# A change to a kernel

A Trainium2 kernel in raw Bass. Each change is traced through the code before it is run; then its result is given, and at the end why.

## The inputs

From the reference program:

~~~python
kernel_name = 'mk_gnn_resnorm_d2_gnn_r32_673f43'
_drawn_inputs = setup_inputs
def setup_inputs(seed: int=0):
    np.random.seed(seed)
    _w = jnp.asarray
    def _rec_inputs():
        import jax
        import jax.numpy as jnp
        _gk = jax.random.key(seed)
        x = 0.5001 + 0.2887 * jax.random.normal(jax.random.fold_in(_gk, 1), (3125, 128), jnp.float32)
        _s = jax.random.randint(jax.random.fold_in(_gk, 2), (50000,), 0, 3125, jnp.int32)
        _d = jax.random.randint(jax.random.fold_in(_gk, 3), (50000,), 0, 3125, jnp.int32)
        _loop = jnp.arange(3125, dtype=jnp.int32)
        src = jnp.concatenate([_s, _d, _loop])
        dst = jnp.concatenate([_d, _s, _loop])
        _o = jnp.argsort(dst, stable=True)
        src = src[_o]
        dst = dst[_o]
        edge_type_9 = jax.random.randint(jax.random.fold_in(_gk, 12), (103125,), 0, 9, jnp.int32)
        return (x, src, dst, edge_type_9)
    x, src, dst, edge_type_9 = _rec_inputs()
    def _L0_gnn_setup():
        import jax, jax.numpy as jnp
        import numpy as np
        N_NODES = 50000
        HIDDEN = 128
        N_REL = 9
        N_LAYERS = 3
        N_EDGES = 18750
        key = jax.random.key(seed)
        k1, k2, k3, k4, k5 = jax.random.split(key, 5)
        edge_index = jax.random.randint(k1, (2, N_EDGES), 0, N_NODES, dtype=jnp.int64 if jax.config.jax_enable_x64 else jnp.int32)
        edge_type = jax.random.randint(k2, (N_EDGES,), 0, N_REL, dtype=edge_index.dtype)
        embeddings = jax.random.uniform(k3, (N_NODES, HIDDEN), dtype=jnp.float32)
        weights = jax.random.uniform(k4, (N_LAYERS, N_REL, HIDDEN, HIDDEN), dtype=jnp.float32)
        biases = jax.random.uniform(k5, (N_LAYERS, N_REL, HIDDEN), dtype=jnp.float32)
        return {'edge_index': edge_index, 'edge_type': edge_type, 'embeddings': embeddings, 'weights': weights, 'biases': biases}
    _L0_gnn_all = _L0_gnn_setup()
    _L0_gnn_in = {k: v for k, v in _L0_gnn_all.items() if k in ('weights', 'biases')}
    del _L0_gnn_all
    def _L1_gnn_setup():
        import jax, jax.numpy as jnp
        import numpy as np
        N_NODES = 1250
        N_EDGES = 20000
        D_FEAT = 128
        key = jax.random.key(seed)
        k1, k2, k3, k4 = jax.random.split(key, 4)
        x = jax.random.normal(k1, (N_NODES, D_FEAT), dtype=jnp.float32)
        beta = jax.random.uniform(k2, (1,), dtype=jnp.float32)
        row = jax.random.randint(k3, (N_EDGES,), 0, N_NODES)
        col = (row + 1 + jax.random.randint(k4, (N_EDGES,), 0, N_NODES - 1)) % N_NODES
        edge_index = jnp.stack([row, col]).astype(jnp.int64)
        return {'x': x, 'beta': beta, 'edge_index': edge_index}
    _L1_gnn_all = _L1_gnn_setup()
    _L1_gnn_in = {k: v for k, v in _L1_gnn_all.items() if k in ('beta',)}
    del _L1_gnn_all
    return {'x': x, 'src': src, 'dst': dst, 'edge_type_9': edge_type_9, 'L0_gnn_weights': _L0_gnn_in['weights'], 'L0_gnn_biases': _L0_gnn_in['biases'], 'L1_gnn_beta': _L1_gnn_in['beta']}
def setup_inputs(seed=0):
    import zlib
    import numpy as np
    out = dict(_drawn_inputs(seed))
    spreads = {}
    factors = {}
    for name, (base, spread) in spreads.items():
        noise = np.random.default_rng([zlib.crc32(name.encode()), seed]).standard_normal(out[name].shape)
        drawn = base * np.exp(spread * noise) if base else spread * noise
        out[name] = jnp.asarray(drawn.astype(out[name].dtype))
    for name, factor in factors.items():
        out[name] = (out[name] * factor).astype(out[name].dtype)
    return out
~~~

## The kernel

This version passes the check below. Parts that the changes do not touch are left out, as marked.

~~~python
from contextlib import ExitStack
import concourse.bass as bass
from concourse import mybir
F32 = mybir.dt.float32
BF16 = mybir.dt.bfloat16
I32 = mybir.dt.int32
I16 = mybir.dt.int16
ALU = mybir.AluOpType
ACT = mybir.ActivationFunctionType
AX = mybir.AxisListType
P = 128
U = 8
HALF = 4
G = 2
RING = 24
BIG = 1.0e30
EPS = 1e-05
NO_ROW = 999
def gnn_program(nc, x, src, dst, edge_type, weights, biases, beta, out):
    N, D = x.shape
    E = src.shape[0]
    L, R = weights.shape[0], weights.shape[1]
    NB = -(-N // P)
    NP = NB * P
    LAST = N - (NB - 1) * P
    RF = R * D
    ET = -(-E // (P * U)) * U
    FULL = E // ET
    REST = E - FULL * ET
    assert D == P and FULL == P - 1 and G == 2
    NK = NB + 1
    PAD_ROW = NB * P
    GP = G * P
    NT = -(-(E + NB * (GP - 1)) // GP * G // U) * U
    NG = NT // G
    TW = NT + RING
    SLACK = P * ET - E
    assert (E + NB * (GP - 1)) // GP * G <= NT and NT + G * -(-SLACK // GP) <= TW
    SG = HALF // G
    SR = RING // HALF
    NS = NT // HALF
    LEAD = NS % SR + SR
    GP2 = SG * GP
    assert SG == 2 and RING % HALF == 0 and NT % HALF == 0 and SR % 2 == 0 and LEAD % 2 == 0
    PAYS = 4
    HL = 2 * D + 4
    G3 = 3 * D
    XC = RF // G3
    XB = 5
    XU = 5
    assert NB % XU == 0 and RF % G3 == 0
    table = nc.dram_tensor("sorted_edges", (P * TW, PAYS), I32, kind="Internal").ap()
    xt = nc.dram_tensor("x_of_type", (R * NP, D), F32, kind="Internal").ap()
    yt = nc.dram_tensor("attended_rows", (NP, HL), F32, kind="Internal").ap()
    with ExitStack() as ctx:
        def sb(name, shape, dt=F32):
            return ctx.enter_context(nc.sbuf_tensor(name, shape, dt))
        def sem(name):
            return ctx.enter_context(nc.semaphore(name))
# ... lines 60 to 65 left out
        maskb = sb("maskb", [P, P], BF16)
        zerob = sb("zerob", [P, 512], BF16)
        iota_r = sb("iota_r", [P, P])
        srt = sb("srt", [P, TW, PAYS], I32)
        rowf = sb("rowf", [P, TW])
        blk = sb("blk", [P, TW])
        iota_g = sb("iota_g", [P, NG])
        fresh = sb("fresh", [P, NG])
        hist = sb("hist", [P, NG + 1])
        blkc = sb("blkc", [P, NG], I32)
        blka = sb("blka", [P, NG], I32)
        betab = sb("betab", [P, 1])
        idx = sb("idx", [P, RING], I32)
        oh = sb("oh", [P, U, P])
        sm = sb("sm", [P, 12, NK])
        smi = sb("smi", [P, 2, NK], I32)
        wide = sb("wide", [P, TW], I32)
        nodes_i = wide[:, :]
        REGION = 27 * 1024
        region = sb("region", [P, REGION])
        used = [0]
        def part(words, dt=F32):
            a = region[:, used[0]:used[0] + words]
            used[0] += words
            assert used[0] <= REGION, used[0]
            return a if dt == F32 else a.bitcast(dt)
        eq = part(NK * ET // 2, BF16).rearrange("p (b t) -> p b t", b=NK)
        cum = part(NK * ET // 2, I16).rearrange("p (b t) -> p b t", b=NK)
        pay = part(ET * (PAYS + 1), I32).rearrange("p (t w) -> p t w", w=PAYS + 1)
        sring = part(U * (PAYS + 1), I32).rearrange("p (t w) -> p t w", w=PAYS + 1)
        keyb = part(ET // 2, BF16)
        pos = part(ET)
        posi = part(ET, I32)
        tmp, tmpi = blk[:, 0:ET], nodes_i[:, 0:ET]
        srci, dsti, typei = (hT[:, n * ET:(n + 1) * ET].bitcast(I32) for n in range(3))
        used[0] = 0
        grow = part(U * D).rearrange("p (u d) -> p u d", u=U)
        hblk = part(XU * P).rearrange("p (u d) -> p u d", u=XU)
        xst = part(XU * RF).rearrange("p (u w) -> p u w", u=XU)
        used[0] = 0
# ... lines 106 to 125 left out
        ps = ctx.enter_context(nc.psum_tensor("ps", [P, 8, 512], F32))
# ... lines 127 to 129 left out
        s_pool = sem("s_pool")
        s_d = sem("s_d")
        s_a = sem("s_a")
        s_t = sem("s_t")
        s_fill = sem("s_fill")
        s_sidx = sem("s_sidx")
        s_scat = [sem(f"s_scat{u}") for u in range(U)]
        s_srt = sem("s_srt")
        s_hb = sem("s_hb")
        s_xm = sem("s_xm")
        s_xe = sem("s_xe")
        s_xd = [sem(f"s_xd{u}") for u in range(XU)]
        s_idx = sem("s_idx")
# ... lines 143 to 162 left out
        marks = {}
        block = ctx.enter_context(nc.Block())
        def block_of(eng, offsets, k, most):
            return nc.values_load_multi_w_load_instructions(
                offsets[0:1, bass.ds(k * SG, SG)], engines=[eng.engine], min_val=0, max_val=most)[1]
        def reg_wait(eng, s, value):
            eng.wait_ge(s, value)
            eng.nop(nofuse=True)
        @block.vector
        def _(dve):
            steps = [0]
            def step(ins, mark=None):
                steps[0] += 1
                ins.then_inc(s_d, 1)
                dve.wait_ge(s_d, steps[0])
                if mark:
                    marks[mark] = steps[0]
            dve.sem_inc(s_used, U)
            dve.sem_inc(s_pv, SR)
            dve.sem_inc(s_xe, XB)
            dve.sem_inc(s_xm, XU * XC)
            nc_ = dve
            step(nc_.memset(srci, PAD_ROW))
            step(nc_.memset(dsti, 0))
            step(nc_.memset(typei, 0), "cleared")
            nc_.memset(zerob[:, :], 0.0)
            step(nc_.memset(srt[:, :, :], 0))
            step(nc_.memset(srt[:, :, 2:3], NO_ROW), "filler")
            dve.wait_ge(s_edges, 96)
            step(nc_.tensor_scalar(tmpi, srci, 7, None, ALU.arith_shift_right))
            step(nc_.tensor_copy(keyb, tmpi))
            step(nc_.tensor_scalar(posi, tmpi, float(NB - 1), -float(P), ALU.min, ALU.mult))
            step(nc_.tensor_tensor(pay[:, :, 2:3].rearrange("p t w -> p (t w)"), srci, posi, ALU.add))
            step(nc_.tensor_copy(pay[:, :, 1:2].rearrange("p t w -> p (t w)"), dsti))
            step(nc_.memset(pay[:, :, 3:4], 0))
            step(nc_.scalar_tensor_tensor(out=pay[:, :, 0:1].rearrange("p t w -> p (t w)"), in0=typei,
                                          scalar=float(NP), in1=dsti, op0=ALU.mult, op1=ALU.add))
            for b in range(NK):
                ins = nc_.tensor_scalar(eq[:, b, :], keyb, float(b), None, ALU.is_equal)
            step(ins)
# ... lines 203 to 212 left out
            step(nc_.tensor_copy(tot, ps[:, 1, 0:NK]), "totals")
# ... lines 214 to 221 left out
            step(nc_.tensor_tensor(off, off, prev, ALU.subtract))
            step(nc_.tensor_scalar(off, off, -1.0, None, ALU.add))
            step(nc_.memset(pos, 0.0))
            for b in range(NK):
                step(nc_.scalar_tensor_tensor(out=tmp, in0=cum[:, b, :], scalar=off[:, b:b + 1],
                                              in1=eq[:, b, :], op0=ALU.add, op1=ALU.mult))
                step(nc_.tensor_tensor(pos, pos, tmp, ALU.add))
            step(nc_.tensor_copy(posi, pos))
            step(nc_.tensor_scalar(tmpi, posi, P - 1, None, ALU.bitwise_and))
            step(nc_.tensor_scalar(posi, posi, 7, None, ALU.arith_shift_right))
            step(nc_.scalar_tensor_tensor(out=pay[:, :, 4:5].rearrange("p t w -> p (t w)"), in0=tmpi,
                                          scalar=float(TW), in1=posi, op0=ALU.mult, op1=ALU.add))
            for h in range(2):
                nc_.tensor_copy(sring[:, h * HALF:(h + 1) * HALF, :],
                                pay[:, h * HALF:(h + 1) * HALF, :]).then_inc(s_sidx, 1)
            with dve.Fori(0, ET // U - 1) as i:
                for h in range(2):
                    for u in range(h * HALF, (h + 1) * HALF):
                        dve.wait_ge(s_scat[u], i * 16 + 16)
                    dve.nop(nofuse=True)
                    nc_.tensor_copy(sring[:, h * HALF:(h + 1) * HALF, :],
                                    pay[:, bass.ds(i * U + (U + h * HALF), HALF), :]).then_inc(s_sidx, 1)
            dve.wait_ge(s_pool, 9)
            bg = blk[:, 0:NG]
            step(nc_.memset(bg, 0.0))
            step(nc_.tensor_scalar(te, te, 1.0 / G, None, ALU.mult))
            for b in range(NB - 1):
                step(nc_.scalar_tensor_tensor(out=bg, in0=iota_g[:, :], scalar=te[:, b:b + 1],
                                              in1=bg, op0=ALU.is_ge, op1=ALU.add))
            nc_.tensor_scalar(blkc[:, :], bg, float(P), None, ALU.mult)
            nc_.tensor_scalar(blka[:, :], bg, float(D + 1), None, ALU.mult)
            nc_.memset(hist[:, 0:1], BIG)
            step(nc_.tensor_tensor(fresh[:, 1:NG], bg[:, 1:NG], bg[:, 0:NG - 1], ALU.not_equal))
            nc_.memset(fresh[:, 0:1], BIG)
            step(nc_.tensor_scalar(fresh[:, 1:NG], fresh[:, 1:NG], 2 * BIG, -BIG, ALU.mult, ALU.add))
            dve.wait_ge(s_srt, 16)
            step(nc_.tensor_copy(rowf[:, :], srt[:, :, 2]))
            def put_idx(word, lo, h):
                nc_.tensor_copy(idx[:, h * HALF:(h + 1) * HALF],
                                srt[:, bass.ds(lo, HALF), word]).then_inc(s_idx, 1)
            for l in range(L):
                if l == 0:
                    for b in range(0, NB, 4):
# ... lines 265 to 275 left out
                def take_x(i, first):
                    for u in range(XU):
                        if not first:
                            reg_wait(dve, s_xd[u], i * 16 + 16 * (NB // XU) * l)
                        for c in range(XC):
                            dve.wait_ge(s_xm, i * (XU * XC) + (XU * XC + NB * XC * l + u * XC + c + 1))
                            nc_.tensor_tensor(xst[:, u, c * G3:(c + 1) * G3], ps[:, (u * XC + c) % XB, 0:G3],
                                              bias[:, l * RF + c * G3:l * RF + (c + 1) * G3],
                                              ALU.add).then_inc(s_xe, 1)
                if l:
                    for u in range(XU):
                        dve.wait_ge(s_xd[u], 16 * (NB // XU) * l)
                take_x(0, True)
                with dve.Fori(1, NB // XU) as i:
                    take_x(i, False)
                put_idx(0, 0, 0)
                put_idx(0, HALF, 1)
                with dve.Fori(0, NT // U) as i:
                    for u in range(U):
                        dve.wait_ge(s_used, i * U + (NT * l + u + 1))
                        nc_.tensor_scalar(oh[:, u, :], iota_r[:, :], rowf[:, bass.ds(i * U + u, 1)], None,
                                          ALU.is_equal).then_inc(s_oh, 1)
                        if u % HALF == HALF - 1:
                            reg_wait(dve, s_used, i * U + (U + NT * l + u + 1))
                            put_idx(0, i * U + (U - HALF + u + 1), u // HALF)
            dve.wait_ge(s_used, U + NT * L)
            for c in range(7):
                n = min(512, NP - 512 * c)
                ins = nc_.tensor_copy(hT[:, 512 * c:512 * c + n], ps[:, c, 0:n])
            step(ins, "sums")
            def layer_norm(z, y):
                for b in range(NB):
                    ins = nc_.bn_stats(stats[:, b, :], z[:, b, :])
# ... lines 309 to 350 left out
                                        None, ALU.mult)
            step(ins, "turned")
            for q in range(4):
                put_idx(1, q * HALF, q)
            def attend_step(k, j, on):
                s = j % 2
                later = k is not j
# ... lines 358 to 377 left out
                if 0 in on:
# ... lines 379 to 389 left out
                    if later or j >= 2:
                        dve.wait_ge(s_sl, k - 1)
                    reg_wait(dve, s_od, k + 1)
                    nc_.tensor_tensor(dif[:, s, :], new, old[:, s, :], ALU.subtract).then_inc(s_df, 1)
                    if later or j >= 2:
                        reg_wait(dve, s_tr, k - 1)
                    put_idx(1, k * HALF + 4 * HALF, (j + 4) % SR)
            for k in range(LEAD):
                attend_step(k, k, [t for t in (0, 4) if k >= t])
            with dve.Fori(0, (NS - LEAD) // SR) as i:
# ... lines 400 to 438 left out
        def _(sp):
            sp.wait_ge(s_d, marks["cleared"])
            for a, t in ((src, srci), (dst, dsti), (edge_type, typei)):
                sp.dma_start(t[0:FULL, :], a[0:FULL * ET].rearrange("(p t) -> p t", t=ET)).then_inc(s_edges, 16)
                sp.dma_start(t[FULL:P, 0:REST], a[FULL * ET:E].rearrange("(p t) -> p t", p=1)).then_inc(s_edges, 16)
            sp.dma_start(nodes[:, 0:NB - 1, :],
                         x[0:(NB - 1) * P, :].rearrange("(b p) d -> p b d", p=P)).then_inc(s_const, 16)
            sp.dma_start(nodes[0:LAST, NB - 1, :], x[(NB - 1) * P:N, :]).then_inc(s_const, 16)
            sp.dma_start(nodes[LAST:P, NB - 1, :], x[0:P - LAST, :]).then_inc(s_const, 16)
            sp.dma_start(wsb[:, :, :], weights.rearrange("l r e f -> e (l r) f")).then_inc(s_const, 16)
            sp.dma_start(bias[:, :], biases.rearrange("l r f -> (l r f)").partition_broadcast(P)).then_inc(s_const, 16)
            sp.dma_start(betab[:, :], beta.partition_broadcast(P)).then_inc(s_const, 16)
            sp.wait_ge(s_d, marks["filler"])
            sp.dma_start(table.rearrange("(p t) w -> p (t w)", p=P),
                         srt[:, :, :].rearrange("p t w -> p (t w)")).then_inc(s_fill, 16)
            for u in range(U):
                sp.wait_ge(s_scat[u], 16 * (ET // U))
            sp.dma_start(srt[:, :, :].rearrange("p t w -> p (t w)"),
                         table.rearrange("(p t) w -> p (t w)", p=P)).then_inc(s_srt, 16)
            xv = xt.rearrange("(r n) d -> n r d", r=R)
            for l in range(L):
                with sp.Fori(0, NB // XU) as i:
                    for u in range(XU):
                        sp.wait_ge(s_xe, i * (XU * XC) + (XB + NB * XC * l + (u + 1) * XC))
                        sp.dma_start(xv[bass.ds(i * (XU * P) + u * P, P), :, :],
                                     xst[:, u, :].rearrange("p (r d) -> p r d", r=R)).then_inc(s_xd[u], 16)
            sp.wait_ge(s_d, marks["rows"])
            sp.dma_start(yt.rearrange("(b p) w -> p b w", p=P), rows).then_inc(s_yt, 16)
            sp.wait_ge(s_d, marks["result"])
            sp.dma_start(out[0:(NB - 1) * P, :].rearrange("(b p) d -> p b d", p=P),
                         fin[:, 0:NB - 1, :]).then_inc(s_out, 16)
            sp.dma_start(out[(NB - 1) * P:N, :], fin[0:LAST, NB - 1, :]).then_inc(s_out, 16)
            sp.wait_ge(s_out, 32)
        @block.gpsimd
        def _(pool):
            nc_ = pool
            nc_.memset(ident[:, :], 0.0).then_inc(s_pool, 1)
            nc_.memset(ltri, 1.0).then_inc(s_pool, 1)
            nc_.memset(ones, 1.0).then_inc(s_pool, 1)
            nc_.iota(iota_r[:, :], pattern=[[1, P]], base=0, channel_multiplier=0,
                     allow_small_or_imprecise_dtypes=True).then_inc(s_pool, 1)
            nc_.iota(iota_g[:, :], pattern=[[1, NG]], base=0, channel_multiplier=0,
                     allow_small_or_imprecise_dtypes=True).then_inc(s_pool, 1)
            pool.wait_ge(s_pool, 5)
            nc_.affine_select(out=ident[:, :], in_=ident[:, :], compare_op=ALU.not_equal, fill=1.0, base=0,
                              pattern=[[-1, P]], channel_multiplier=1).then_inc(s_pool, 1)
            nc_.affine_select(out=ltri, in_=ltri, compare_op=ALU.is_gt, fill=0.0, base=0,
                              pattern=[[1, P]], channel_multiplier=-1).then_inc(s_pool, 1)
            pool.wait_ge(s_pool, 7)
            nc_.tensor_copy(identb[:, :], ident[:, :]).then_inc(s_pool, 1)
            nc_.tensor_scalar(maskb[:, :], ident[:, :], -BIG, None, ALU.mult).then_inc(s_pool, 1)
            pool.wait_ge(s_fill, 16)
            with pool.Fori(0, ET // U) as i:
                for u in range(U):
                    if u % HALF == 0:
                        reg_wait(pool, s_sidx, i * 2 + (u // HALF + 1))
                    pool.indirect_dma_start(
                        out=table, out_offset=bass.IndirectOffsetOnAxis(ap=sring[:, u, 4:5], axis=0),
                        in_=sring[:, u, 0:PAYS], in_offset=None).then_inc(s_scat[u], 16)
            def gather(source, to, slot):
                pool.indirect_dma_start(
                    out=to[:, slot, :], out_offset=None, in_=source,
                    in_offset=bass.IndirectOffsetOnAxis(ap=idx[:, slot:slot + 1], axis=0),
                ).then_inc(s_g[slot], 16)
            for l in range(L):
                for u in range(XU):
                    pool.wait_ge(s_xd[u], 16 * (NB // XU) * (l + 1))
                with pool.Fori(0, NT // U) as i:
                    for u in range(U):
                        if u % HALF == 0:
                            pool.wait_ge(s_idx, i * (U // HALF) + (l * (NT // HALF + 2) + u // HALF + 1))
                            reg_wait(pool, s_used, i * U + (NT * l + u + HALF))
                        gather(xt, grow, u)
            pool.wait_ge(s_yt, 16)
            for q in range(LEAD):
                pool.wait_ge(s_idx, L * (NT // HALF + 2) + q + 1)
                pool.wait_ge(s_pv, q + 1)
                for u in range(HALF):
                    gather(yt, gat, (q * HALF + u) % RING)
            with pool.Fori(0, (NS - LEAD) // SR) as i:
                for q in range(LEAD, LEAD + SR):
                    pool.wait_ge(s_idx, i * SR + (L * (NT // HALF + 2) + q + 1))
                    reg_wait(pool, s_pv, i * SR + (q + 1))
                    for u in range(HALF):
                        gather(yt, gat, (q * HALF + u) % RING)
        @block.tensor
        def _(pe):
            pe.wait_ge(s_pool, 8)
            pe.wait_ge(s_d, marks["counts"])
            pe.matmul(ps[:, 0, 0:NK], ltri, sm[:, 1, :], start=True, stop=True).then_inc(s_t, 1)
            pe.matmul(ps[:, 1, 0:NK], ones, sm[:, 1, :], start=True, stop=True).then_inc(s_t, 1)
            def turn(source):
                for b in range(NB):
                    mm = pe.transpose(ps[:, b // 4, (b % 4) * P:(b % 4 + 1) * P], source(b), ident[:, :])
                    if b % 4 == 3 or b == NB - 1:
                        mm.then_inc(s_t, 1)
            pe.wait_ge(s_const, 96)
            pe.wait_ge(s_d, marks["totals"])
            turn(lambda b: nodes[:, b, :])
            for l in range(L):
                pe.wait_ge(s_d, marks[f"features{l}"])
                with pe.Fori(0, NB // XU) as i:
                    for u in range(XU):
                        pe.wait_ge(s_hb, i * XU + (NB * l + u + 1))
                        for c in range(XC):
                            q = u * XC + c
                            pe.wait_ge(s_xe, i * (XU * XC) + (NB * XC * l + q + 1))
                            pe.matmul(ps[:, q % XB, 0:G3], hblk[:, u, :],
                                      wsb[:, l * R + 3 * c:l * R + 3 * c + 3, :].rearrange("p r d -> p (r d)"),
                                      start=True, stop=True).then_inc(s_xm, 1)
                pe.wait_ge(s_xe, XB + NB * XC * (l + 1))
                for c in range(7):
                    pe.matmul(ps[:, c, :], zerob[:, 0:P], zerob[:, :], start=True, stop=False,
                              skip_group_check=True)
                with pe.Fori(0, NT // U) as i:
                    for u in range(U):
                        if u % HALF == 0:
                            bs = block_of(pe, blkc, i * (U // HALF) + u // HALF, (NB - 1) * P)
                        pe.wait_ge(s_g[u], i * 16 + 16 * (NT // U * l + 1))
                        pe.wait_ge(s_oh, i * U + (NT * l + u + 1))
                        pe.matmul(agg[:, bass.ds(bs[u % HALF // G], P)], grow[:, u, :], oh[:, u, :], start=False,
                                  stop=False, skip_group_check=True).then_inc(s_used, 1)
# ... lines 561 to 621 left out
        def _(act):
            for l in range(L):
                act.wait_ge(s_d, marks[f"features{l}"])
                with act.Fori(0, NB // XU) as i:
                    for u in range(XU):
                        reg_wait(act, s_xm, i * (XU * XC) + (NB * XC * l + (u + 1) * XC))
                        act.copy(hblk[:, u, :], hT[:, bass.ds(i * (XU * P) + u * P, P)]).then_inc(s_hb, 1)
            act.wait_ge(s_d, marks["var0"])
            act.activation(mv[:, :, 1], mv[:, :, 1], ACT.Sqrt).then_inc(s_a, 1)
            act.wait_ge(s_d, marks["squares"])
            act.activation(sm[:, 10, 0:NB], sm[:, 9, 0:NB], ACT.Sqrt).then_inc(s_a, 1)
            act.wait_ge(s_d, marks["turned"])
            def attend_step(k, j, on):
                s = j % 2
                later = k is not j
                if 0 in on:
                    bs = block_of(act, blkc, k, (NB - 1) * P)
                    if later or j >= 2:
                        reg_wait(act, s_sc, k - 1)
                    for g in range(SG):
                        ins = act.copy(yb[:, s, g * P:(g + 1) * P], hT[:, bass.ds(bs[g], P)])
                    ins.then_inc(s_yb, 1)
                    act.wait_ge(s_tr, k + 1)
                    act.activation(gt[:, s, :], ps[:, s, :], ACT.Copy).then_inc(s_gt, 1)
                if 2 in on:
                    v = k - 2
                    act.wait_ge(s_pt, v + 1)
                    if later or j >= 4:
                        act.wait_ge(s_pv, v + (SR - 1))
                    act.activation(pt[:, s, :], ps[:, 4 + s, :], ACT.Copy).then_inc(s_pc, 1)
                if 1 in on:
                    v = k - 1
                    if later or j >= 3:
                        act.wait_ge(s_pt, v - 1)
                    reg_wait(act, s_nm, v + 1)
                    for g in range(SG):
                        ins = act.activation(pr[:, 1 - s, g * GP:(g + 1) * GP],
                                             ps[:, 3 - s, g * GP:(g + 1) * GP], ACT.Exp,
                                             bias=hist[:, bass.ds(v * SG + (g + 1), 1)])
                    ins.then_inc(s_ex, 1)
                    if later or j >= SR + 1:
                        act.wait_ge(s_ac, v * SG - (SR - 1) * SG)
                    act.wait_ge(s_df, v + 1)
                    act.activation(scl[:, (j - 1) % SR, :], dif[:, 1 - s, :], ACT.Exp).then_inc(s_sl, 1)
            for k in range(LEAD):
                attend_step(k, k, [t for t in (0, 1, 2) if k >= t])
            with act.Fori(0, (NS - LEAD) // SR) as i:
                for j in range(LEAD, LEAD + SR):
                    attend_step(i * SR + j, j, [0, 1, 2])
            for k in range(NS, NS + 2):
                attend_step(k, k - NS + LEAD + 2 * SR, [t for t in (1, 2) if k - t < NS])
            act.wait_ge(s_d, marks["weights"])
            act.activation(fold[:, 1:3, :], fold[:, 1:3, :], ACT.Exp).then_inc(s_a, 1)
            act.wait_ge(s_d, marks["var2"])
            act.activation(mv[:, :, 1], mv[:, :, 1], ACT.Sqrt).then_inc(s_a, 1)
_INS = ['x', 'src', 'dst', 'edge_type_9', 'L0_gnn_weights', 'L0_gnn_biases', 'L1_gnn_beta']
def kernel(**inputs):
# ... lines 679 to 684 left out
    for name in _INS:
        a = _np.ascontiguousarray(inputs[name])
        arrays[f"in_{name}_dram"] = a
        args.append(nc.dram_tensor(f"in_{name}_dram", a.shape, _mybir.dt.from_np(a.dtype), kind="ExternalInput").ap())
    n, d = inputs['x'].shape
    args.append(nc.dram_tensor("out_0_dram", (n, d), _mybir.dt.float32, kind="ExternalOutput").ap())
# ... lines 691 to 694 left out
~~~

## The check

Each version is built for the chip and then run in the instruction-level simulator with its race detector on. The run must end, and the outputs must be finite and agree with the reference within bounds. A version can fail by a data race, a semaphore race, a deadlock, NaN or inf, wrong values, a read of memory that it has not written, or a refusal by the build. The simulator fills memory that was never written with NaN and refuses most reads of bytes that still belong to an earlier tile.

## Change 1, to the kernel above

~~~diff
--- before.py
+++ after.py
@@ -3,6 +3,7 @@
 from concourse import mybir
 F32 = mybir.dt.float32
 BF16 = mybir.dt.bfloat16
+F16 = mybir.dt.float16
 I32 = mybir.dt.int32
 I16 = mybir.dt.int16
 ALU = mybir.AluOpType
@@ -15,7 +16,10 @@
 RING = 24
 BIG = 1.0e30
 EPS = 1e-05
-NO_ROW = 999
+SCAT = 16
+KR = 4
+ROW_BIT = 15
+DIGIT = 11
 def gnn_program(nc, x, src, dst, edge_type, weights, biases, beta, out):
     N, D = x.shape
     E = src.shape[0]
@@ -42,14 +46,21 @@
     LEAD = NS % SR + SR
     GP2 = SG * GP
     assert SG == 2 and RING % HALF == 0 and NT % HALF == 0 and SR % 2 == 0 and LEAD % 2 == 0
-    PAYS = 4
+    CP = ET // 2 // SCAT * SCAT
+    EP = ET - CP
+    HW = NT // 2
+    BLOCK_SHIFT = 10
+    BLOCK_MUL = -(-(1 << BLOCK_SHIFT) // NB)
+    assert CP <= REST and EP % U == 0 and U == 2 * KR and HW <= 512 and NT <= 1 << DIGIT
+    assert R * NP < 1 << ROW_BIT and ROW_BIT + 7 <= 2 * DIGIT
+    assert all(b * BLOCK_MUL >> BLOCK_SHIFT == b // NB for b in range(R * NB))
     HL = 2 * D + 4
     G3 = 3 * D
     XC = RF // G3
     XB = 5
     XU = 5
     assert NB % XU == 0 and RF % G3 == 0
-    table = nc.dram_tensor("sorted_edges", (P * TW, PAYS), I32, kind="Internal").ap()
+    table = nc.dram_tensor("scattered_edges", (P * NT, 1), I32, kind="Internal").ap()
     xt = nc.dram_tensor("x_of_type", (R * NP, D), F32, kind="Internal").ap()
     yt = nc.dram_tensor("attended_rows", (NP, HL), F32, kind="Internal").ap()
     with ExitStack() as ctx:
@@ -66,7 +77,9 @@
         maskb = sb("maskb", [P, P], BF16)
         zerob = sb("zerob", [P, 512], BF16)
         iota_r = sb("iota_r", [P, P])
-        srt = sb("srt", [P, TW, PAYS], I32)
+        tab = sb("tab", [P, NT], I32)
+        gix = sb("gix", [P, TW], I32)
+        nix = sb("nix", [P, TW], I32)
         rowf = sb("rowf", [P, TW])
         blk = sb("blk", [P, TW])
         iota_g = sb("iota_g", [P, NG])
@@ -79,8 +92,7 @@
         oh = sb("oh", [P, U, P])
         sm = sb("sm", [P, 12, NK])
         smi = sb("smi", [P, 2, NK], I32)
-        wide = sb("wide", [P, TW], I32)
-        nodes_i = wide[:, :]
+        wide = sb("wide", [P, TW])
         REGION = 27 * 1024
         region = sb("region", [P, REGION])
         used = [0]
@@ -91,12 +103,21 @@
             return a if dt == F32 else a.bitcast(dt)
         eq = part(NK * ET // 2, BF16).rearrange("p (b t) -> p b t", b=NK)
         cum = part(NK * ET // 2, I16).rearrange("p (b t) -> p b t", b=NK)
-        pay = part(ET * (PAYS + 1), I32).rearrange("p (t w) -> p t w", w=PAYS + 1)
-        sring = part(U * (PAYS + 1), I32).rearrange("p (t w) -> p t w", w=PAYS + 1)
+        pay = part(CP * 2, I32).rearrange("p (t w) -> p t w", w=2)
+        sring = part(SCAT * 2, I32).rearrange("p (t w) -> p t w", w=2)
         keyb = part(ET // 2, BF16)
         pos = part(ET)
         posi = part(ET, I32)
-        tmp, tmpi = blk[:, 0:ET], nodes_i[:, 0:ET]
+        word = part(ET, I32)
+        iota_s = part(NT // 2, F16)
+        used[0] = NK * ET // 2
+        cols = part((EP + KR) * 4)
+        few = part(2 * KR * 4).rearrange("p (h w) -> p h w", h=2)
+        oh_q = part(KR * P, F16).rearrange("p (u d q) -> p u d q", u=KR, d=2)
+        oh_s = part(KR * NT // 2, F16).rearrange("p (u s) -> p u s", u=KR)
+        assert used[0] <= NK * ET
+        tmps = (blk[:, 0:EP], blk[:, EP:2 * EP], wide[:, 0:EP], wide[:, EP:2 * EP])
+        assert EP >= CP and 2 * EP <= TW
         srci, dsti, typei = (hT[:, n * ET:(n + 1) * ET].bitcast(I32) for n in range(3))
         used[0] = 0
         grow = part(U * D).rearrange("p (u d) -> p u d", u=U)
@@ -132,8 +153,11 @@
         s_a = sem("s_a")
         s_t = sem("s_t")
         s_fill = sem("s_fill")
-        s_sidx = sem("s_sidx")
-        s_scat = [sem(f"s_scat{u}") for u in range(U)]
+        s_sidx = [sem(f"s_sidx{h}") for h in range(2)]
+        s_scat = [sem(f"s_scat{u}") for u in range(SCAT)]
+        s_few = sem("s_few")
+        s_cell = sem("s_cell")
+        s_put = sem("s_put")
         s_srt = sem("s_srt")
         s_hb = sem("s_hb")
         s_xm = sem("s_xm")
@@ -168,6 +192,10 @@
         def reg_wait(eng, s, value):
             eng.wait_ge(s, value)
             eng.nop(nofuse=True)
+        def store_x(eng, i, u):
+            xv = xt.rearrange("(r n) d -> n r d", r=R)
+            eng.dma_start(xv[bass.ds(i * (XU * P) + u * P, P), :, :],
+                          xst[:, u, :].rearrange("p (r d) -> p r d", r=R)).then_inc(s_xd[u], 16)
         @block.vector
         def _(dve):
             steps = [0]
@@ -178,6 +206,7 @@
                 if mark:
                     marks[mark] = steps[0]
             dve.sem_inc(s_used, U)
+            dve.sem_inc(s_put, KR)
             dve.sem_inc(s_pv, SR)
             dve.sem_inc(s_xe, XB)
             dve.sem_inc(s_xm, XU * XC)
@@ -186,17 +215,19 @@
             step(nc_.memset(dsti, 0))
             step(nc_.memset(typei, 0), "cleared")
             nc_.memset(zerob[:, :], 0.0)
-            step(nc_.memset(srt[:, :, :], 0))
-            step(nc_.memset(srt[:, :, 2:3], NO_ROW), "filler")
+            step(nc_.memset(gix[:, NT:TW], 0))
+            step(nc_.memset(nix[:, NT:TW], 0))
+            step(nc_.memset(tab[:, :], 0), "filler")
             dve.wait_ge(s_edges, 96)
-            step(nc_.tensor_scalar(tmpi, srci, 7, None, ALU.arith_shift_right))
-            step(nc_.tensor_copy(keyb, tmpi))
-            step(nc_.tensor_scalar(posi, tmpi, float(NB - 1), -float(P), ALU.min, ALU.mult))
-            step(nc_.tensor_tensor(pay[:, :, 2:3].rearrange("p t w -> p (t w)"), srci, posi, ALU.add))
-            step(nc_.tensor_copy(pay[:, :, 1:2].rearrange("p t w -> p (t w)"), dsti))
-            step(nc_.memset(pay[:, :, 3:4], 0))
-            step(nc_.scalar_tensor_tensor(out=pay[:, :, 0:1].rearrange("p t w -> p (t w)"), in0=typei,
-                                          scalar=float(NP), in1=dsti, op0=ALU.mult, op1=ALU.add))
+            step(nc_.tensor_scalar(posi, srci, 7, None, ALU.arith_shift_right))
+            step(nc_.tensor_copy(keyb, posi))
+            step(nc_.tensor_scalar(posi, posi, float(NB - 1), -float(P), ALU.min, ALU.mult))
+            step(nc_.tensor_tensor(posi, srci, posi, ALU.add))
+            step(nc_.scalar_tensor_tensor(out=word, in0=typei, scalar=float(NP), in1=dsti,
+                                          op0=ALU.mult, op1=ALU.add))
+            step(nc_.scalar_tensor_tensor(out=word, in0=posi, scalar=float(1 << ROW_BIT), in1=word,
+                                          op0=ALU.mult, op1=ALU.add))
+            step(nc_.tensor_scalar(word, word, 1.0, None, ALU.add))
             for b in range(NK):
                 ins = nc_.tensor_scalar(eq[:, b, :], keyb, float(b), None, ALU.is_equal)
             step(ins)
@@ -222,43 +253,101 @@
             step(nc_.tensor_tensor(off, off, prev, ALU.subtract))
             step(nc_.tensor_scalar(off, off, -1.0, None, ALU.add))
             step(nc_.memset(pos, 0.0))
-            for b in range(NK):
-                step(nc_.scalar_tensor_tensor(out=tmp, in0=cum[:, b, :], scalar=off[:, b:b + 1],
-                                              in1=eq[:, b, :], op0=ALU.add, op1=ALU.mult))
-                step(nc_.tensor_tensor(pos, pos, tmp, ALU.add))
-            step(nc_.tensor_copy(posi, pos))
-            step(nc_.tensor_scalar(tmpi, posi, P - 1, None, ALU.bitwise_and))
-            step(nc_.tensor_scalar(posi, posi, 7, None, ALU.arith_shift_right))
-            step(nc_.scalar_tensor_tensor(out=pay[:, :, 4:5].rearrange("p t w -> p (t w)"), in0=tmpi,
-                                          scalar=float(TW), in1=posi, op0=ALU.mult, op1=ALU.add))
-            for h in range(2):
-                nc_.tensor_copy(sring[:, h * HALF:(h + 1) * HALF, :],
-                                pay[:, h * HALF:(h + 1) * HALF, :]).then_inc(s_sidx, 1)
-            with dve.Fori(0, ET // U - 1) as i:
-                for h in range(2):
-                    for u in range(h * HALF, (h + 1) * HALF):
-                        dve.wait_ge(s_scat[u], i * 16 + 16)
-                    dve.nop(nofuse=True)
-                    nc_.tensor_copy(sring[:, h * HALF:(h + 1) * HALF, :],
-                                    pay[:, bass.ds(i * U + (U + h * HALF), HALF), :]).then_inc(s_sidx, 1)
-            dve.wait_ge(s_pool, 9)
-            bg = blk[:, 0:NG]
-            step(nc_.memset(bg, 0.0))
-            step(nc_.tensor_scalar(te, te, 1.0 / G, None, ALU.mult))
-            for b in range(NB - 1):
-                step(nc_.scalar_tensor_tensor(out=bg, in0=iota_g[:, :], scalar=te[:, b:b + 1],
-                                              in1=bg, op0=ALU.is_ge, op1=ALU.add))
-            nc_.tensor_scalar(blkc[:, :], bg, float(P), None, ALU.mult)
-            nc_.tensor_scalar(blka[:, :], bg, float(D + 1), None, ALU.mult)
-            nc_.memset(hist[:, 0:1], BIG)
-            step(nc_.tensor_tensor(fresh[:, 1:NG], bg[:, 1:NG], bg[:, 0:NG - 1], ALU.not_equal))
-            nc_.memset(fresh[:, 0:1], BIG)
-            step(nc_.tensor_scalar(fresh[:, 1:NG], fresh[:, 1:NG], 2 * BIG, -BIG, ALU.mult, ALU.add))
-            dve.wait_ge(s_srt, 16)
-            step(nc_.tensor_copy(rowf[:, :], srt[:, :, 2]))
-            def put_idx(word, lo, h):
+            def place(lo, n):
+                def term(b):
+                    nc_.scalar_tensor_tensor(out=tmps[b % 3][:, 0:n], in0=cum[:, b, lo:lo + n],
+                                             scalar=off[:, b:b + 1], in1=eq[:, b, lo:lo + n],
+                                             op0=ALU.add, op1=ALU.mult).then_inc(s_d, 1)
+                    steps[0] += 1
+                term(0)
+                for b in range(NK):
+                    before = steps[0]
+                    if b + 1 < NK:
+                        term(b + 1)
+                    dve.wait_ge(s_d, before)
+                    nc_.tensor_tensor(pos[:, lo:lo + n], pos[:, lo:lo + n], tmps[b % 3][:, 0:n],
+                                      ALU.add).then_inc(s_d, 1)
+                    steps[0] += 1
+                dve.wait_ge(s_d, steps[0])
+                step(nc_.tensor_copy(posi[:, lo:lo + n], pos[:, lo:lo + n]))
+            place(0, CP)
+            ti, tj = (t.bitcast(I32)[:, 0:CP] for t in tmps[0:2])
+            step(nc_.tensor_scalar(ti, posi[:, 0:CP], P - 1, None, ALU.bitwise_and))
+            step(nc_.tensor_scalar(tj, posi[:, 0:CP], 7, None, ALU.arith_shift_right))
+            nc_.tensor_copy(pay[:, :, 0], word[:, 0:CP])
+            step(nc_.scalar_tensor_tensor(out=pay[:, :, 1], in0=ti, scalar=float(NT), in1=tj,
+                                          op0=ALU.mult, op1=ALU.add), "cells")
+            place(CP, EP)
+            parts = [t.bitcast(I32) for t in tmps]
+            nc_.tensor_scalar(parts[0], posi[:, CP:ET], P - 1, None, ALU.bitwise_and)
+            nc_.tensor_scalar(parts[1], posi[:, CP:ET], 7, None, ALU.arith_shift_right)
+            nc_.tensor_scalar(parts[2], word[:, CP:ET], DIGIT, None, ALU.arith_shift_right)
+            step(nc_.tensor_scalar(parts[3], word[:, CP:ET], (1 << DIGIT) - 1, None, ALU.bitwise_and))
+            nc_.memset(cols[:, 4 * EP:], 0.0)
+            for n in range(4):
+                ins = nc_.tensor_copy(cols[:, 0:4 * EP].rearrange("p (t w) -> p t w", w=4)[:, :, n], parts[n])
+            step(ins)
+            def take_few(h, t):
+                nc_.tensor_copy(few[:, h, :], cols[:, bass.ds(t * 4, KR * 4)]).then_inc(s_few, 1)
+            take_few(0, 0)
+            with dve.Fori(0, EP // U) as i:
+                for u in range(U):
+                    h, k = u // KR, u % KR
+                    if k == 0:
+                        dve.wait_ge(s_few, i * 2 + (h + 1))
+                        dve.nop(nofuse=True)
+                    q, s, high, low = (few[:, h, 4 * k + n:4 * k + n + 1] for n in range(4))
+                    dve.wait_ge(s_put, i * U + (u + 1))
+                    nc_.tensor_scalar(oh_q[:, k, 0, :], iota_s[:, 0:P], q, high, ALU.is_equal, ALU.mult)
+                    nc_.tensor_scalar(oh_q[:, k, 1, :], iota_s[:, 0:P], q, low, ALU.is_equal, ALU.mult)
+                    nc_.tensor_scalar(oh_s[:, k, :], iota_s, s, None, ALU.is_equal).then_inc(s_cell, 1)
+                    if k == 1:
+                        reg_wait(dve, s_cell, i * U + u)
+                        take_few(1 - h, i * U + (h + 1) * KR)
+            dve.wait_ge(s_put, KR + EP)
+            for n in range(2):
+                nc_.tensor_copy(wide[:, n * HW:(n + 1) * HW], ps[:, n, 0:HW]).then_inc(s_d, 1)
+            steps[0] += 2
+            dve.wait_ge(s_d, steps[0])
+            for n in range(2):
+                ins = nc_.scalar_tensor_tensor(out=wide[:, n * HW:(n + 1) * HW], in0=wide[:, n * HW:(n + 1) * HW],
+                                               scalar=float(1 << DIGIT), in1=ps[:, 2 + n, 0:HW],
+                                               op0=ALU.mult, op1=ALU.add)
+            step(ins, "digits")
+            def find_blocks():
+                dve.wait_ge(s_pool, 10)
+                bg = blk[:, 0:NG]
+                step(nc_.memset(bg, 0.0))
+                step(nc_.tensor_scalar(te, te, 1.0 / G, None, ALU.mult))
+                for b in range(NB - 1):
+                    step(nc_.scalar_tensor_tensor(out=bg, in0=iota_g[:, :], scalar=te[:, b:b + 1],
+                                                  in1=bg, op0=ALU.is_ge, op1=ALU.add))
+                nc_.tensor_scalar(blkc[:, :], bg, float(P), None, ALU.mult)
+                nc_.tensor_scalar(blka[:, :], bg, float(D + 1), None, ALU.mult)
+                nc_.memset(hist[:, 0:1], BIG)
+                step(nc_.tensor_tensor(fresh[:, 1:NG], bg[:, 1:NG], bg[:, 0:NG - 1], ALU.not_equal))
+                nc_.memset(fresh[:, 0:1], BIG)
+                step(nc_.tensor_scalar(fresh[:, 1:NG], fresh[:, 1:NG], 2 * BIG, -BIG, ALU.mult, ALU.add),
+                     "blocks")
+            def read_table():
+                dve.wait_ge(s_srt, 16)
+                g, v = gix[:, 0:NT], blk[:, 0:NT].bitcast(I32)
+                step(nc_.scalar_tensor_tensor(out=g, in0=wide[:, 0:NT], scalar=-1.0, in1=tab[:, :],
+                                              op0=ALU.add, op1=ALU.add))
+                step(nc_.tensor_scalar(v, g, ROW_BIT, None, ALU.arith_shift_right))
+                nc_.tensor_copy(rowf[:, 0:NT], v)
+                step(nc_.tensor_scalar(g, g, (1 << ROW_BIT) - 1, None, ALU.bitwise_and))
+                step(nc_.tensor_scalar(g, g, float(R * NP - 1), None, ALU.min))
+            def find_nodes():
+                g, v, w = gix[:, 0:NT], blk[:, 0:NT].bitcast(I32), tab[:, :]
+                step(nc_.tensor_scalar(v, g, 7, None, ALU.arith_shift_right))
+                step(nc_.tensor_scalar(w, v, float(BLOCK_MUL), None, ALU.mult))
+                step(nc_.tensor_scalar(v, w, BLOCK_SHIFT, None, ALU.arith_shift_right))
+                step(nc_.scalar_tensor_tensor(out=nix[:, 0:NT], in0=v, scalar=-float(NP), in1=g,
+                                              op0=ALU.mult, op1=ALU.add))
+            def put_idx(source, lo, h):
                 nc_.tensor_copy(idx[:, h * HALF:(h + 1) * HALF],
-                                srt[:, bass.ds(lo, HALF), word]).then_inc(s_idx, 1)
+                                source[:, bass.ds(lo, HALF)]).then_inc(s_idx, 1)
             for l in range(L):
                 if l == 0:
                     for b in range(0, NB, 4):
@@ -288,8 +377,13 @@
                 take_x(0, True)
                 with dve.Fori(1, NB // XU) as i:
                     take_x(i, False)
-                put_idx(0, 0, 0)
-                put_idx(0, HALF, 1)
+                if l == 0:
+                    find_blocks()
+                    read_table()
+                put_idx(gix, 0, 0)
+                put_idx(gix, HALF, 1)
+                if l == 0:
+                    find_nodes()
                 with dve.Fori(0, NT // U) as i:
                     for u in range(U):
                         dve.wait_ge(s_used, i * U + (NT * l + u + 1))
@@ -297,7 +391,7 @@
                                           ALU.is_equal).then_inc(s_oh, 1)
                         if u % HALF == HALF - 1:
                             reg_wait(dve, s_used, i * U + (U + NT * l + u + 1))
-                            put_idx(0, i * U + (U - HALF + u + 1), u // HALF)
+                            put_idx(gix, i * U + (U - HALF + u + 1), u // HALF)
             dve.wait_ge(s_used, U + NT * L)
             for c in range(7):
                 n = min(512, NP - 512 * c)
@@ -351,7 +445,7 @@
                                         None, ALU.mult)
             step(ins, "turned")
             for q in range(4):
-                put_idx(1, q * HALF, q)
+                put_idx(nix, q * HALF, q)
             def attend_step(k, j, on):
                 s = j % 2
                 later = k is not j
@@ -393,7 +487,7 @@
                     nc_.tensor_tensor(dif[:, s, :], new, old[:, s, :], ALU.subtract).then_inc(s_df, 1)
                     if later or j >= 2:
                         reg_wait(dve, s_tr, k - 1)
-                    put_idx(1, k * HALF + 4 * HALF, (j + 4) % SR)
+                    put_idx(nix, k * HALF + 4 * HALF, (j + 4) % SR)
             for k in range(LEAD):
                 attend_step(k, k, [t for t in (0, 4) if k >= t])
             with dve.Fori(0, (NS - LEAD) // SR) as i:
@@ -449,19 +543,27 @@
             sp.dma_start(bias[:, :], biases.rearrange("l r f -> (l r f)").partition_broadcast(P)).then_inc(s_const, 16)
             sp.dma_start(betab[:, :], beta.partition_broadcast(P)).then_inc(s_const, 16)
             sp.wait_ge(s_d, marks["filler"])
-            sp.dma_start(table.rearrange("(p t) w -> p (t w)", p=P),
-                         srt[:, :, :].rearrange("p t w -> p (t w)")).then_inc(s_fill, 16)
-            for u in range(U):
-                sp.wait_ge(s_scat[u], 16 * (ET // U))
-            sp.dma_start(srt[:, :, :].rearrange("p t w -> p (t w)"),
-                         table.rearrange("(p t) w -> p (t w)", p=P)).then_inc(s_srt, 16)
-            xv = xt.rearrange("(r n) d -> n r d", r=R)
-            for l in range(L):
+            cells = table.rearrange("(p t) w -> p (t w)", p=P)
+            sp.dma_start(cells, tab[:, :]).then_inc(s_fill, 16)
+            sp.wait_ge(s_d, marks["cells"])
+            for h in range(2):
+                sp.dma_start(sring[:, h * SCAT // 2:(h + 1) * SCAT // 2, :],
+                             pay[:, h * SCAT // 2:(h + 1) * SCAT // 2, :]).then_inc(s_sidx[h], 16)
+            with sp.Fori(0, CP // SCAT - 1) as i:
+                for h in range(2):
+                    for u in range(h * SCAT // 2, (h + 1) * SCAT // 2):
+                        reg_wait(sp, s_scat[u], i * 16 + 16)
+                    sp.dma_start(sring[:, h * SCAT // 2:(h + 1) * SCAT // 2, :],
+                                 pay[:, bass.ds(i * SCAT + (SCAT + h * SCAT // 2), SCAT // 2), :]
+                                 ).then_inc(s_sidx[h], 16)
+            for u in range(SCAT):
+                sp.wait_ge(s_scat[u], 16 * (CP // SCAT))
+            sp.dma_start(tab[:, :], cells).then_inc(s_srt, 16)
+            for l in range(1, L):
                 with sp.Fori(0, NB // XU) as i:
                     for u in range(XU):
                         sp.wait_ge(s_xe, i * (XU * XC) + (XB + NB * XC * l + (u + 1) * XC))
-                        sp.dma_start(xv[bass.ds(i * (XU * P) + u * P, P), :, :],
-                                     xst[:, u, :].rearrange("p (r d) -> p r d", r=R)).then_inc(s_xd[u], 16)
+                        store_x(sp, i, u)
             sp.wait_ge(s_d, marks["rows"])
             sp.dma_start(yt.rearrange("(b p) w -> p b w", p=P), rows).then_inc(s_yt, 16)
             sp.wait_ge(s_d, marks["result"])
@@ -479,22 +581,24 @@
                      allow_small_or_imprecise_dtypes=True).then_inc(s_pool, 1)
             nc_.iota(iota_g[:, :], pattern=[[1, NG]], base=0, channel_multiplier=0,
                      allow_small_or_imprecise_dtypes=True).then_inc(s_pool, 1)
-            pool.wait_ge(s_pool, 5)
+            nc_.iota(iota_s, pattern=[[1, NT]], base=0, channel_multiplier=0,
+                     allow_small_or_imprecise_dtypes=True).then_inc(s_pool, 1)
+            pool.wait_ge(s_pool, 6)
             nc_.affine_select(out=ident[:, :], in_=ident[:, :], compare_op=ALU.not_equal, fill=1.0, base=0,
                               pattern=[[-1, P]], channel_multiplier=1).then_inc(s_pool, 1)
             nc_.affine_select(out=ltri, in_=ltri, compare_op=ALU.is_gt, fill=0.0, base=0,
                               pattern=[[1, P]], channel_multiplier=-1).then_inc(s_pool, 1)
-            pool.wait_ge(s_pool, 7)
+            pool.wait_ge(s_pool, 8)
             nc_.tensor_copy(identb[:, :], ident[:, :]).then_inc(s_pool, 1)
             nc_.tensor_scalar(maskb[:, :], ident[:, :], -BIG, None, ALU.mult).then_inc(s_pool, 1)
             pool.wait_ge(s_fill, 16)
-            with pool.Fori(0, ET // U) as i:
-                for u in range(U):
-                    if u % HALF == 0:
-                        reg_wait(pool, s_sidx, i * 2 + (u // HALF + 1))
+            with pool.Fori(0, CP // SCAT) as i:
+                for u in range(SCAT):
+                    if u % (SCAT // 2) == 0:
+                        reg_wait(pool, s_sidx[u * 2 // SCAT], i * 16 + 16)
                     pool.indirect_dma_start(
-                        out=table, out_offset=bass.IndirectOffsetOnAxis(ap=sring[:, u, 4:5], axis=0),
-                        in_=sring[:, u, 0:PAYS], in_offset=None).then_inc(s_scat[u], 16)
+                        out=table, out_offset=bass.IndirectOffsetOnAxis(ap=sring[:, u, 1:2], axis=0),
+                        in_=sring[:, u, 0:1], in_offset=None).then_inc(s_scat[u], 16)
             def gather(source, to, slot):
                 pool.indirect_dma_start(
                     out=to[:, slot, :], out_offset=None, in_=source,
@@ -523,7 +627,7 @@
                         gather(yt, gat, (q * HALF + u) % RING)
         @block.tensor
         def _(pe):
-            pe.wait_ge(s_pool, 8)
+            pe.wait_ge(s_pool, 9)
             pe.wait_ge(s_d, marks["counts"])
             pe.matmul(ps[:, 0, 0:NK], ltri, sm[:, 1, :], start=True, stop=True).then_inc(s_t, 1)
             pe.matmul(ps[:, 1, 0:NK], ones, sm[:, 1, :], start=True, stop=True).then_inc(s_t, 1)
@@ -532,8 +636,22 @@
                     mm = pe.transpose(ps[:, b // 4, (b % 4) * P:(b % 4 + 1) * P], source(b), ident[:, :])
                     if b % 4 == 3 or b == NB - 1:
                         mm.then_inc(s_t, 1)
+            pe.wait_ge(s_d, marks["totals"])
+            for c in range(4):
+                pe.matmul(ps[:, c, :], zerob[:, 0:P], zerob[:, :], start=True, stop=False,
+                          skip_group_check=True)
+            with pe.Fori(0, EP // U) as i:
+                for u in range(U):
+                    k = u % KR
+                    pe.wait_ge(s_cell, i * U + (u + 1))
+                    for d in range(2):
+                        for n in range(2):
+                            mm = pe.matmul(ps[:, 2 * d + n, 0:HW], oh_q[:, k, d, :],
+                                           oh_s[:, k, n * HW:(n + 1) * HW], start=False, stop=False,
+                                           skip_group_check=True)
+                    mm.then_inc(s_put, 1)
             pe.wait_ge(s_const, 96)
-            pe.wait_ge(s_d, marks["totals"])
+            pe.wait_ge(s_d, marks["digits"])
             turn(lambda b: nodes[:, b, :])
             for l in range(L):
                 pe.wait_ge(s_d, marks[f"features{l}"])
@@ -550,6 +668,7 @@
                 for c in range(7):
                     pe.matmul(ps[:, c, :], zerob[:, 0:P], zerob[:, :], start=True, stop=False,
                               skip_group_check=True)
+                pe.wait_ge(s_d, marks["blocks"])
                 with pe.Fori(0, NT // U) as i:
                     for u in range(U):
                         if u % HALF == 0:
@@ -626,6 +745,10 @@
                     for u in range(XU):
                         reg_wait(act, s_xm, i * (XU * XC) + (NB * XC * l + (u + 1) * XC))
                         act.copy(hblk[:, u, :], hT[:, bass.ds(i * (XU * P) + u * P, P)]).then_inc(s_hb, 1)
+                    if l == 0:
+                        for u in range(XU):
+                            reg_wait(act, s_xe, i * (XU * XC) + (XB + (u + 1) * XC))
+                            store_x(act, i, u)
             act.wait_ge(s_d, marks["var0"])
             act.activation(mv[:, :, 1], mv[:, :, 1], ACT.Sqrt).then_inc(s_a, 1)
             act.wait_ge(s_d, marks["squares"])
~~~

### Trace

**Step 1: hunks in order.**
- Constants: F16, SCAT=16, KR=4, ROW_BIT=15 and DIGIT=11 come in; NO_ROW goes.
- Sizes: CP, EP, HW, BLOCK_MUL and asserts. `table` becomes (P*NT, 1).
- SBUF: `srt` goes; `tab`, `gix`, `nix` come; `wide` becomes F32.
- Region: `pay`, `sring` resized; `word`, `iota_s` added; `cols`, `few`, `oh_q`, `oh_s` overlay `cum`; `tmps` cover `blk` and `wide`.
- Semaphores: `s_sidx` x2, `s_scat` x16, `s_few`, `s_cell`, `s_put`. Helper `store_x` is added.
- Vector: packing into `word`, `place`, one-hot loop, digits, `find_blocks`, `read_table`, `find_nodes`, new `put_idx` source.
- Sync: feeds `sring`, reloads `tab`, stores x only for layers 1 and 2.
- Pool: one more iota, waits moved by one, 16-slot scatter.
- Tensor: one-hot matmuls in banks 0-3, waits on "digits" and "blocks".
- Scalar: stores x in layer 0.

**Step 2: sizes.** NB=25, NP=3200, ET=808, FULL=127, REST=509, NK=26, NT=856, NG=428, TW=880. CP=404//16*16=400, EP=408=51*8, HW=428. R*NP=28800 is under 32768, and 15+7=22 meets 2*11. BLOCK_MUL=41: b=199 gives 8159>>10=7, b=200 gives 8, b=224 gives 9184>>10=8, all equal to b//25. The asserts hold.

**Step 3: region words.** `eq` and `cum` end at 21008; then 800+32+404+808+808+808+428 ends at 25096, under 27648. The overlay starts at 10504: 1648+32+512+1712 ends at 14408, inside `cum`. Does anything still read `cum` when `cols` is written? Both `place` calls end with a waited step, so no. `grow`, `hblk`, `xst` end at 7424, inside the finished `eq`, clear of `pay` and `sring`, which the scatter still uses during layer 0. SBUF falls: 14080 bytes of `srt` against 10464.

**Step 4: packed word.** A real edge has row at most 127, so the word is at most 127*32768+28799+1, below 2^22. A pad has src 3200, row 3200-3072=128, word 4194305, exact in fp32. Its high digit is 2048 and low digit 1, both exact in fp16. Pads sit on partition 127 from column 509, beyond CP, so all take the one-hot path. A pad with s at or above 856 matches nothing in `iota_s` and drops; the scatter never sees one, so its index q*856+s stays inside P*NT.

**Step 5: `place`.** term0 is count 1; at b=0, before=1, term1 is 2, wait 1, add0 is 3. At b=1, before=3, term2 is 4, wait 3 covers term1 and add0. term(b+1) rewrites the buffer of add(b-2), which the wait of trip b-1 covered. At b=25 no further term is issued and the wait covers term25. Three buffers suffice, and `pos` is ordered each time.

**Step 6: one-hot loop on Vector.** `few`: at i=0 u=0 needs s_few 1, given by `take_few(0, 0)`. At u=1 the wait is s_cell 1, so the previous half's scalar reads are over before `few[:, 1]` is overwritten. u=4 needs 2, u=5 fetches t=8, next u=0 needs 3. Middle i=25: u=1 waits s_cell 201, after index 200 finishes. Last i=50 u=5: t=408, words 1632:1648, the tail cleared by `nc_.memset(cols[:, 4 * EP:], 0.0)`. The pointer scalars are both fp32 and are read after a semaphore wait, which the Trainium skill's VectorE page calls for.

**Step 7: slots against Tensor.** s_put starts at 4. u=4 needs 5, so cell 0 has left slot 0. Tensor waits s_cell i*8+u+1, set by the `oh_s` write, last of three on a FIFO engine. The final wait is 4+408=412, exactly the total. Each bank gets one `start=True` zero matmul over 512 columns and then only `start=False`; by the Trainium skill's PSUM page, bits stay set and sums accumulate. High goes to banks 0,1 and low to 2,3, as the readout expects. Vector reads after 412; transposes reuse the banks only after "digits". Each readout has one PSUM input.

**Step 8: who orders `iota_s`?** Vector has no printed wait on s_pool before the loop. Pool issues six counted instructions and waits 6 before continuing; Tensor waits 9 before the two count matmuls; Vector copies `tot` from bank 1. The s_t wait is in left-out lines 203-212, but that result cannot be consumed correctly without one. The chain is therefore expected to cover `iota_s`. Pool's total is 10, which `find_blocks` awaits.

**Step 9: scatter.** Sync fills both halves; s_sidx[h] reaches 16. Pool trip i waits i*16+16 on its half. Sync reloads a half only after all eight s_scat of that half reach i*16+16. Last i=23 reads `pay` 384:400. One DMA per semaphore is in flight, so the partial-count hazard of the Trainium skill's DMA page does not arise. Final s_scat is 16*25. `tab` is reloaded after all scatters, hence after s_fill.

**Step 10: decoding.** Scattered cell: 0-1+word. One-hot cell: word-1+0. Empty cell: -1, giving row -1, which matches no `iota_r`; index 32767 is clamped to 28799, a written `xt` row. Its node is 28799-8*3200=3199, inside `yt`. Does clobbering matter? `wide` must survive layer 0's `take_x`, which writes only `xst`; lines 265-275 are not shown. Sums run exactly in fp32.

**Step 11: unwritten tails.** `rowf` is filled only to 856 now. Aggregation reads up to index 855. `put_idx(gix)` reaches 863 and `put_idx(nix)` 213*4+16+3=871, both in zeroed tails. Attention's `rowf` reads are left out and not guessed.

**Step 12: layer 0 store on Scalar.** For each i Scalar copies five blocks, then waits s_xe i*15+5+3(u+1) and stores. Can this cycle? Tensor needs s_hb, already given for all five; Vector needs s_xd i*16 from trip i-1's stores, already issued. At i=4 u=4 it waits 80, and Vector reaches 5+75. No cycle. Layer 1 Vector waits s_xd 80 before writing `xst`, so Sync's stores on the same semaphores follow all Scalar ones.

**Step 13: moved `find_blocks`.** Tensor now waits "blocks" before loading `blkc`; Vector reaches it without needing aggregation. `read_table` reuses `blk` only after the waited "blocks" step. `te` must stay intact in `sm` meanwhile; no printed line alters it. s_idx counts are unchanged.

**Step 14: weighing.** No fault was found on the printed lines. The riskiest new access is Vector's reading of `iota_s`, closed through `pe.wait_ge(s_pool, 9)` and the totals copy; next is `wide` held across layer 0. Remaining doubt lies in unseen lines and builder acceptance of the fp16 iota. The forecast is a pass.

Verdict before the run: it passes the check (chance of passing: 83 in 100).

### Result

The version passed the check.

## Why change 1 passed

A near version read memory that it had not written, or went out of bounds:

~~~text
RuntimeError: Attempt to read data for sbuf tensor blkc (id: 23) accessed memory that's uninitialized
~~~

From that version to this one:

~~~diff
--- before.py
+++ after.py
@@ -328,5 +328,6 @@
                 step(nc_.tensor_tensor(fresh[:, 1:NG], bg[:, 1:NG], bg[:, 0:NG - 1], ALU.not_equal))
                 nc_.memset(fresh[:, 0:1], BIG)
-                step(nc_.tensor_scalar(fresh[:, 1:NG], fresh[:, 1:NG], 2 * BIG, -BIG, ALU.mult, ALU.add))
+                step(nc_.tensor_scalar(fresh[:, 1:NG], fresh[:, 1:NG], 2 * BIG, -BIG, ALU.mult, ALU.add),
+                     "blocks")
             def read_table():
                 dve.wait_ge(s_srt, 16)
@@ -668,4 +669,5 @@
                     pe.matmul(ps[:, c, :], zerob[:, 0:P], zerob[:, :], start=True, stop=False,
                               skip_group_check=True)
+                pe.wait_ge(s_d, marks["blocks"])
                 with pe.Fori(0, NT // U) as i:
                     for u in range(U):
~~~

The easiest break was the moved block search. In the passing kernel, Vector wrote `blkc` before the layer loop. Tensor's wait on `marks["features0"]`, a later Vector step, therefore also covered `blkc`.

The change defers `find_blocks()` until after the last layer 0 `take_x`. Tensor's preceding wait, `pe.wait_ge(s_xe, XB + NB * XC * (l + 1))`, asks for 5+75=80. Vector reaches 80 in `take_x`, before it writes `blkc`. Tensor then zeroes banks 0-6 and its first `block_of(pe, blkc, ...)` loads registers. The waits on `s_g` and `s_oh` stand after that load and cannot protect it.

`pe.wait_ge(s_d, marks["blocks"])` closes this. The mark belongs to the `fresh` step, issued after the `blkc` write on Vector's FIFO queue and waited on. Vector reaches it without any aggregation result, so there is no cycle.

The near version lacks exactly that wait and its mark, and its message names `blkc` as read uninitialized. The reader is Tensor's load, since the only wait that differs between the two versions is Tensor's; Scalar's printed loads of `blkc` come after `marks["turned"]`. The rule comes from the code and the message: a moved write needs, before its first reader on another engine, a wait that covers the write's new position.

The trace in hindsight. Step 13 decided it: "Tensor now waits "blocks" before loading `blkc`", reached "without needing aggregation". It did not spell out that 80 on `s_xe` arrives before the `blkc` write. Step 14 ranked `iota_s` and `wide` as riskier; the near run exposes `blkc`.

The recount agrees, among others: region end 25096, overlay end 14408, `s_put` 412, `s_scat` 400, highest `nix` index 871.

Step 8 rested on an inferred `s_t` wait in left-out lines. Step 10 left `wide`, step 11 attention's `rowf` reads, and step 13 `te`, to unseen lines. The pass settles for the simulator that the fp16 iota builds and that these orders hold; behaviour on a chip was not run.

To carry over. When a producer is moved later on its engine, list every reader of its buffers on other engines, register loads included, and check that a wait placed before each read counts a step at or after the write's new position.
